# Two-layer mean-aggregation graph network followed by a fixed-capacity mixture of experts

A Trainium2 kernel in raw Bass, and a series of changes to it. Each change is traced through the code, then its result is given.

The kernel gives each engine its own instruction queue inside one block and orders them with counted semaphores. Both graph layers run over five tiles of 250 nodes: `sums` aggregates in PSUM banks 0 and 1, `products` applies the dense weights in banks 2 and 3, and `back` turns the rows into banks 4 and 5. In layer 2, `second` adds the residual and normalises each row, `gates` forms the gate logits, and a selection phase gives each of eight experts 187 slots. The expert phase streams weights through a four-slot ring: `load` fills `raw`, `high` writes the leading part `whi`, and `low` writes the remainder `wlo` in four pieces per chunk. Gathers, the two expert matrix products and an accumulating scatter follow, each behind its own count.

## The inputs

The reference program's inputs, by name, type and shape:

~~~text
x: float32 [1250, 512]
src: int32 [20000]
dst: int32 [20000]
L0_gnn_W1l: float32 [512, 512]
L0_gnn_b1: float32 [512]
L0_gnn_W1r: float32 [512, 512]
L0_gnn_W2l: float32 [512, 512]
L0_gnn_b2: float32 [512]
L0_gnn_W2r: float32 [512, 512]
L0_ffn_gate_w: float32 [8, 512]
L0_ffn_gate_b: float32 [8]
L0_ffn_w1: float32 [8, 512, 2048]
L0_ffn_b1: float32 [8, 2048]
L0_ffn_w2: float32 [8, 2048, 512]
L0_ffn_b2: float32 [8, 512]
~~~

## The kernel

This version passes the check below. Parts that the changes do not touch are left out, as marked.

~~~python
from contextlib import ExitStack
import concourse.bass as bass
from concourse import mybir
F32 = mybir.dt.float32
F32R = mybir.dt.float32r
F16 = mybir.dt.float16
BF16 = mybir.dt.bfloat16
I32 = mybir.dt.int32
ALU = mybir.AluOpType
ACT = mybir.ActivationFunctionType
AX = mybir.AxisListType
ds = bass.ds
N, D, E = 1250, 512, 20000
NE, HID, TOPK = 8, 2048, 2
CAP = int(1.2 * N / NE)
P = 128
BL = 125
NB = N // BL
TL = 2 * BL
NT = N // TL
KD = D // P
KH = HID // P
CH = 125
NCH = E // CH
UN = 4
NP = NCH // UN
HALF = NCH // 2
SRCW = 1254
BANKW = SRCW // 3
EPS = 1e-5
BITS = 3
CANDS = 2 ** BITS - 1
ROUNDS = 30 // BITS
HS = 94
HN = (HS, CAP - HS)
SLOTS = 2 * HS
EXACT = 4096
RING = 4
CHUNK = KD * D
MC = D // P
NC = HID // D
STEPS = (("up", 0), ("up", 1), ("down", 0), ("up", 2), ("down", 1), ("up", 3), ("down", 2), ("down", 3))
NS = len(STEPS)
AHEAD = RING - 1
PIECES = 4
LEAD = 2
LOWS = (2, 3, 5, 3, 5, 3, 5, 6)
assert len(LOWS) == NS and sum(LOWS) == PIECES * NS
BIG = 1000.0
class Chain:
    def __init__(self, eng, sem):
        self.eng, self.sem, self.n, self.calls = eng, sem, 0, 0
    def link(self, ins):
        self.n = self.n + 1
        self.calls += 1
        ins.then_inc(self.sem, 1)
        self.eng.wait_ge(self.sem, self.n)
    def enter(self, i, per):
        self.before = (self.n, self.calls)
        self.n = self.n + i * per
    def leave(self, count, per):
        n, calls = self.before
        assert self.calls - calls == per, (self.calls - calls, per)
        self.n = n + count * per
def gnn_moe(nc, x_in, src_in, dst_in, w1l, gb1, w1r, w2l, gb2, w2r, gate_w, gate_b, fw1, fb1, fw2, fb2, out):
    with ExitStack() as ctx:
        def sb(name, shape, dt=F32):
            return ctx.enter_context(nc.sbuf_tensor(name, shape, dt))
        def sem(name):
            return ctx.enter_context(nc.semaphore(name))
# ... lines 71 to 101 left out
        def g_sb(name, shape, dt=F32, stack=gnn):
            return stack.enter_context(nc.sbuf_tensor(name, shape, dt))
        with ExitStack() as view:
            x_sb = g_sb("x_sb", [P, NB, D], stack=view)
        CT = g_sb("CT", [P, NB, N], F32R)
# ... lines 107 to 117 left out
            def e_sb(name, shape, dt=F32):
                return g_sb(name, shape, dt, edge)
# ... lines 120 to 141 left out
        with ExitStack() as first:
            xh = g_sb("xh", [P, NB, D], F32R, first)
            xl = g_sb("xl", [P, NB, D], F32R, first)
            WA = g_sb("WA", [P, KD, D], stack=first)
# ... lines 146 to 191 left out
        psum = ctx.enter_context(nc.psum_tensor("banks", [P, 8, 512], F32))
        c_rows = nc.dram_tensor("c_rows", [N, N], F32, kind="Internal").ap()
        rows2 = nc.dram_tensor("xn2_rows", [N, D], F32, kind="Internal").ap()
# ... lines 195 to 290 left out
        added = sem("added")
        def cols(bank, k, width, parts=P, start=0):
            return psum[0:parts, bank, start:start + k * width].rearrange("p (k n) -> p k n", k=k)
        xrows = x_in.rearrange("(b p) d -> p b d", p=BL)
        block = ctx.enter_context(nc.Block())
        @block.sync
        def _(sp):
# ... lines 298 to 326 left out
            def full_C(layer, t):
                T = NT * layer + t
                for j in range(2):
                    if j == 0:
                        if not (isinstance(T, int) and T == 0):
                            sp.wait_ge(agg, 2 * T)
                        for par in range(2):
                            sp.wait_ge(c_saved[par], 16 * (NB // 2 + 1))
                    else:
                        sp.wait_ge(full_used, T + 1)
                    for b in range(NB):
                        sp.dma_start(CTfull[0:BL, b, :],
                                     c_rows[ds(t * TL + j * BL, BL), b * BL:(b + 1) * BL].rearrange("d s -> s d"),
                                     allow_slow_non_contiguous=True).then_inc(full_in, 16)
            with sp.If(largest > EXACT):
                full_C(0, 0)
                with sp.Fori(1, NT) as t:
                    full_C(0, t)
            sp.wait_ge(agg, 2 * NT)
            for i, a in enumerate((w2l, w2r)):
                sp.dma_start(WBraw[:, i], a.rearrange("(k p) n -> p k n", p=P)).then_inc(wb_loaded, 16)
            for j in range(2):
                sp.dma_start(x_res[0:BL, j, :], x_in[j * BL:(j + 1) * BL, :]).then_inc(res_in, 16)
            with sp.If(largest > EXACT):
                full_C(1, 0)
            def save(t):
                for j in range(2):
                    sp.wait_ge(x2_ready, 2 * t + j + 1)
                    sp.dma_start(out[ds(t * TL + j * BL, BL), :], x_res[0:BL, j, :]).then_inc(x2_saved, 16)
                for j in range(2):
                    sp.wait_ge(xn2_ready, 2 * t + j + 1)
                    sp.dma_start(rows2[ds(t * TL + j * BL, BL), :], xs[0:BL, j, :]).then_inc(xn2_saved[j], 16)
            with sp.Fori(0, NT - 1) as t:
                save(t)
                sp.wait_ge(x2_saved, 32 * (t + 1))
                for j in range(2):
                    sp.dma_start(x_res[0:BL, j, :], x_in[ds((t + 1) * TL + j * BL, BL), :]).then_inc(res_in, 16)
                with sp.If(largest > EXACT):
                    full_C(1, t + 1)
            save(NT - 1)
            def load(e, s):
                kind, c = STEPS[s]
                if kind == "up":
                    a = fw1[ds(e, 1), :, c * D:(c + 1) * D].rearrange("a (k p) n -> p (a k) n", p=P)
                else:
                    a = fw2[ds(e, 1), c * D:(c + 1) * D, :].rearrange("a (k p) n -> p (a k) n", p=P)
                sp.dma_start(raw[:, s % RING, :].rearrange("p (k n) -> p k n", k=KD), a).then_inc(raw_in[s % RING], 16)
            sp.wait_ge(dense, 2 * NT * 2)
            for s in range(RING):
                load(0, s)
            with sp.Fori(0, NE - 1) as e:
                for s in range(RING, NS + RING):
                    sp.wait_ge(lo_done, NS * e + s - RING + 1)
                    load(e + s // NS, s % NS)
            for s in range(RING, NS):
                sp.wait_ge(lo_done, NS * (NE - 1) + s - RING + 1)
                load(NE - 1, s)
            sp.wait_ge(x2_saved, 16 * NB)
        @block.gpsimd
        def _(pool):
# ... lines 387 to 412 left out
            for b in range(NB):
                pool.wait_ge(xs_copied, b + 1)
                g.tensor_tensor(xl[0:BL, b, :], xs[0:BL, b % 2, :], xh[0:BL, b, :].bitcast(F32),
                                ALU.subtract).then_inc(xl_done, 1)
            pool.wait_ge(w_high, 1)
            g.tensor_tensor(WAl[:], WAraw[:], WAh[:].bitcast(F32), ALU.subtract).then_inc(w_low, 1)
            for t in range(NT):
                pool.wait_ge(ht_high, t + 1)
                g.tensor_tensor(hTl[:], hT[:, :, t * TL:(t + 1) * TL], hTh[:].bitcast(F32),
                                ALU.subtract).then_inc(ht_low, 1)
            pool.wait_ge(dense, 2 * NT * 2)
            g.iota(digits[0:BL, ROUNDS - 1], pattern=[[1, CANDS], [0, NE]], base=1,
                   channel_multiplier=0).then_inc(digits_ready, 1)
            def gather(e):
                if e == 0:
                    pool.wait_ge(xn2_saved[0], 16 * NT)
                    pool.wait_ge(xn2_saved[1], 16 * NT)
                pool.wait_ge(idx_ready, e + 1)
                if e > 0:
                    pool.wait_ge(xg_tr, 2 * e)
                for h in range(2):
                    g.indirect_dma_start(out=xg[0:HN[h], h, :], out_offset=None, in_=rows2[:, :],
                                         in_offset=bass.IndirectOffsetOnAxis(ap=idx[0:HN[h], e, h:h + 1], axis=0),
                                         bounds_check=N - 1, oob_is_err=True).then_inc(gathered, 16)
            def scatter(e):
                for h in range(2):
                    pool.wait_ge(y_out, 2 * e + h + 1)
                    if e == 0 and h == 0:
                        pool.wait_ge(x2_saved, 16 * NB)
                    g.indirect_dma_start(out=out[:, :],
                                         out_offset=bass.IndirectOffsetOnAxis(ap=idx[0:HN[h], e, h:h + 1], axis=0),
                                         in_=yrow[0:HN[h], h, :], in_offset=None,
                                         bounds_check=N - 1, oob_is_err=True,
                                         compute_op=ALU.add).then_inc(added, 16)
            def free_rows(e):
                if e > 0:
                    pool.wait_ge(added, 32 * e)
                pool.sem_inc(yrow_free, 1)
            def rest(e, c):
                pool.wait_ge(ghi_done, NC * e + c + 1)
                g.tensor_tensor(gT[:, MC * c:MC * (c + 1), 1, :], gf[:, c % 2],
                                gT[:, MC * c:MC * (c + 1), 0, :].bitcast(F32), ALU.subtract).then_inc(glo_done, 1)
            def slots(e):
                pool.wait_ge(place_ready, 1)
                pool.wait_ge(list_in, e)
                for b in range(NB):
                    one = g.tensor_scalar(slotof[0:BL, b, :], iota[0:BL, 0:SLOTS], place[0:BL, e, b:b + 1], None,
                                          ALU.is_equal)
                one.then_inc(slot_ready, 1)
            gather(0)
            for e in range(NE):
                if e + 1 < NE:
                    slots(e + 1)
                rest(e, 0)
                if e > 0:
                    free_rows(e - 1)
                rest(e, 1)
                if e > 0:
                    scatter(e - 1)
# ... lines 472 to 476 left out
            scatter(NE - 1)
            pool.wait_ge(added, 32 * NE)
        NCONST = 13
        @block.vector
        def _(dve):
# ... lines 482 to 500 left out
            v.tensor_scalar(fe[0:NB, 2:3], fe[0:NB, 0:1], BIG, None, ALU.add)
            v.tensor_scalar(fe[0:NB, 3:4], fe[0:NB, 1:2], 1.0, None, ALU.add).then_inc(fe_ready, 1)
            dve.wait_ge(fe_tr, 1)
            own.link(v.tensor_copy(row[0:1, 0:2, :], cols(2, 2, NB, 1)))
# ... lines 505 to 517 left out
            v.tensor_copy(b2T, psum[:, 3, 2 * P:2 * P + NE * KD])
            v.tensor_copy(gateT[:], cols(4, KD, NE)).then_inc(small_out, 1)
            dve.wait_ge(x_loaded, 16)
            for b in range(NB):
# ... lines 522 to 530 left out
            with dve.Fori(0, NB) as b:
# ... lines 532 to 534 left out
                with dve.Fori(first, end) as i:
                    for j in range(UN):
# ... lines 537 to 539 left out
                        v.tensor_scalar(onesrc[0:CH, j, :], iota[0:CH, :], edgeT[0:CH, 0, ds(UN * i + j, 1)],
                                        None, ALU.is_equal).then_inc(onehot, 1)
            dve.wait_ge(c_free, NB + 1)
            own.link(v.tensor_scalar(rcnt[0:BL], cnt[0:BL], 1.0, None, ALU.max))
# ... lines 544 to 556 left out
            def mean(layer, t):
                T = NT * layer + t
                for h in range(2):
# ... lines 560 to 567 left out
                    v.tensor_tensor(meanTl[:, 2 * h:2 * h + 2, :], meanS[:], meanTh[:, 2 * h:2 * h + 2, :].bitcast(F32),
                                    ALU.subtract).then_inc(mean_done, 1)
            def keep_T(t):
                dve.wait_ge(out_done, KD * (t + 1))
                v.tensor_copy(hT[:, :, ds(t * TL, TL)], outS[:]).then_inc(ht_done, 1)
            def rows_rest(t):
                for j in range(2):
                    dve.wait_ge(h1_high, 2 * t + j + 1)
                    b = ds(2 * t + j, 1)
                    v.tensor_tensor(h1l[0:BL, b, :].rearrange("p a d -> p (a d)"), psum[0:BL, 4 + j, :],
                                    h1h[0:BL, b, :].rearrange("p a d -> p (a d)").bitcast(F32),
                                    ALU.subtract).then_inc(nat_free, 1)
            dve.wait_ge(w_low, 1)
            mean(0, 0)
# ... lines 582 to 585 left out
                rows_rest(t - 1)
                keep_T(t)
                own.leave(NT - 1, 4)
            rows_rest(NT - 1)
            for i, (lead, rest) in enumerate(((WBrh, WBrl), (WBlh, WBll))):
                dve.wait_ge(w_high, i + 2)
                v.tensor_tensor(rest[:], WBraw[:, 1 - i], lead[:].bitcast(F32), ALU.subtract).then_inc(w_low, 1)
            def gate_add(t):
                dve.wait_ge(logit, t + 1)
                v.tensor_tensor(logits[0:BL, ds(2 * t, 2), :], cols(7, 2, NE, BL),
                                gateb[0:BL].unsqueeze(1).to_broadcast([BL, 2, NE]), ALU.add).then_inc(logit_used, 1)
            def second(t, later):
                T = NT + t
                dve.wait_ge(res_in, 32 * (t + 1))
                for j in range(2):
                    dve.wait_ge(nat, 2 * T + j + 1)
                    v.tensor_tensor(x_res[0:BL, j, :], x_res[0:BL, j, :], psum[0:BL, 4 + j, :],
                                    ALU.add).then_inc(x2_ready, 1)
                for j in range(2):
                    dve.wait_ge(x2_ready, 2 * t + j + 1)
                    v.bn_stats(stats[0:BL, j, :], x_res[0:BL, j, :])
                dve.drain()
                for j in range(2):
                    v.bn_aggr(mv[0:BL, j, :], stats[0:BL, j, :])
                dve.drain()
                v.tensor_copy(sd[0:BL, 0:2], mv[0:BL, 0:2, 1]).then_inc(var_ready, 1)
                dve.wait_ge(sd2_ready, t + 1)
                own.link(v.reciprocal(sd[0:BL, 0:2], sd[0:BL, 0:2]))
                for j in range(2):
                    if later:
                        dve.wait_ge(g_tr, 2 * t + j - 1)
                        dve.wait_ge(xn2_saved[j], 16 * t)
                    v.tensor_scalar(xs[0:BL, j, :], x_res[0:BL, j, :], mv[0:BL, j, 0:1], sd[0:BL, j:j + 1],
                                    ALU.subtract, ALU.mult).then_inc(xn2_ready, 1)
            mean(1, 0)
            mean(1, 1)
# ... lines 622 to 635 left out
            gate_add(NT - 1)
            dve.wait_ge(logit_used, NT)
            def per_token(a):
                return a.unsqueeze(2).to_broadcast([BL, NB, NE])
            own.link(v.tensor_reduce(red[0:BL], logits[0:BL], AX.X, ALU.max))
            v.tensor_tensor(prob[0:BL], logits[0:BL], per_token(red[0:BL]), ALU.subtract).then_inc(soft_in, 1)
            dve.wait_ge(soft_out, 1)
            own.link(v.tensor_reduce(red[0:BL], logits[0:BL], AX.X, ALU.add))
# ... lines 644 to 656 left out
            UR = 5
# ... lines 658 to 675 left out
            def per_expert(a):
                return a.unsqueeze(2).to_broadcast([BL, NE, NB])
            def so_far(bank, n):
                dve.wait_ge(pick_sum, n)
                own.link(v.tensor_copy(blocks[0:BL, 0], cols(bank, NE, NB, BL)))
                own.link(v.tensor_tensor_scan(flat(runs[0:BL]), flat(blocks[0:BL, 1]), flat(blocks[0:BL, 0]), 0.0,
                                              ALU.mult, ALU.add))
                own.link(v.tensor_tensor(runs[0:BL], runs[0:BL], blocks[0:BL, 0], ALU.subtract))
                own.link(v.tensor_tensor(runs[0:BL], runs[0:BL], cols(bank + 1, NE, NB, BL), ALU.add))
            def flat(a):
                return a.rearrange("p e b -> p (e b)")
# ... lines 687 to 698 left out
            own.link(v.tensor_tensor(place[0:BL], runs[0:BL], chosen[0:BL], ALU.mult))
            v.tensor_scalar(place[0:BL], place[0:BL], -1.0, None, ALU.add).then_inc(place_ready, 1)
            def lists(e):
                dve.wait_ge(list_in, e + 1)
                own.link(v.tensor_copy(list5[0:HS], cols(6, 2, 5, HS)))
                own.link(v.scalar_tensor_tensor(idxf[0:HS], list5[0:HS, :, 0], float(BL), list5[0:HS, :, 1],
                                                ALU.mult, ALU.add))
                v.tensor_copy(idx[0:HS, ds(e, 1), :].rearrange("p a h -> p (a h)"), idxf[0:HS])
                own.link(v.tensor_tensor(list5[0:HS, :, 2], list5[0:HS, :, 2], list5[0:HS, :, 3], ALU.add))
                v.tensor_tensor(wsl[0:HS, ds(e, 1), :].rearrange("p a h -> p (a h)"), list5[0:HS, :, 2],
                                list5[0:HS, :, 4], ALU.add).then_inc(idx_ready, 1)
            def rows_rest(e):
                for h in range(2):
                    hi, lo = (xgT[:, :, i, h * HS:h * HS + HN[h]] for i in range(2))
                    dve.wait_ge(xg_high, 2 * e + h + 1)
                    v.tensor_tensor(lo, cols(6 + h, KD, HN[h]), hi.bitcast(F32), ALU.subtract).then_inc(xg_out, 1)
            def low(q, s, k):
                if k == 0:
                    dve.wait_ge(hi_done, q + 1)
                piece = ds(k * CHUNK // PIECES, CHUNK // PIECES)
                one = v.tensor_tensor(wlo[:, s % RING, piece], raw[:, s % RING, piece],
                                      whi[:, s % RING, piece].bitcast(F32), ALU.subtract)
                if k == PIECES - 1:
                    one.then_inc(lo_done, 1)
            def join(o, bank):
                return v.tensor_reduce(o, psum[:, bank, 0:2 * SLOTS].rearrange("p (h n) -> p n h", h=2), AX.X, ALU.add)
            def out_T(e):
                dve.wait_ge(down_used, NC * (e + 1))
                dve.wait_ge(yT_done, KD * (e + 1))
                for d in range(KD):
                    join(yS[:, d, :], 2 + d).then_inc(yS_done, 1)
# ... lines 730 to 732 left out
            for k in range(3):
# ... lines 734 to 736 left out
                else:
                    own.link(one)
                if k < 2:
                    own.link(v.tensor_tensor(wsel[0:BL], wsel[0:BL], tok5[0:BL, :, :, 2 + k], ALU.subtract))
            dve.wait_ge(place_ready, 1)
            for b in range(NB):
                one = v.tensor_scalar(slotof[0:BL, b, :], iota[0:BL, 0:SLOTS], place[0:BL, 0, b:b + 1], None,
                                      ALU.is_equal)
            one.then_inc(slot_ready, 1)
            for s in range(LEAD):
                for k in range(PIECES):
                    low(s, s, k)
            lists(0)
            rows_rest(0)
            def expert(e, first=False, last=False):
                n = LEAD * PIECES
                for s, (kind, c) in enumerate(STEPS):
                    todo = [p for p in range(n, n + LOWS[s]) if not (last and p >= NS * PIECES)]
                    n += LOWS[s]
                    if s == 0 and not first:
                        out_T(e - 1)
                    for k in range(MC if kind == "up" else 0):
                        m = MC * c + k
                        dve.wait_ge(tile_in, KH * e + m + 1)
                        if k == 0:
                            dve.wait_ge(glo_done, NC * e + c + 1)
                        join(gf[:, c % 2, k, :], m % 2).then_inc(tile_out, 1)
                        if todo:
                            p = todo.pop(0)
                            low(NS * e + p // PIECES, p // PIECES, p % PIECES)
                    for p in todo:
                        low(NS * e + p // PIECES, p // PIECES, p % PIECES)
                    if s == 4 and not last:
                        lists(e + 1)
                    if s == 7 and not last:
                        rows_rest(e + 1)
# ... lines 773 to 780 left out
        def _(act):
# ... lines 782 to 797 left out
            def norm(b, j, i):
                act.wait_ge(x_again[j], 16 * (i + 1))
                act.wait_ge(xs_tr, b + 1)
                act.wait_ge(xl_done, b + 1)
                col = [a[0:BL, ds(b, 1)] for a in (sd, shift)]
                s.activation(xs[0:BL, j, :], x_raw[0:BL, j, :], ACT.Identity, bias=col[1], scale=col[0]).then_inc(xs_ready, 1)
                act.wait_ge(xs_ready, b + 1)
                s.activation(xh[0:BL, ds(b, 1), :].rearrange("p a d -> p (a d)"), xs[0:BL, j, :],
                             ACT.Copy).then_inc(xs_copied, 1)
            def norm_T(b):
                act.wait_ge(xs_tr, b + 3)
                s.activation(hT[:, :, ds(b * BL, BL)], cols(6, KD, BL), ACT.Copy).then_inc(xs_out, 1)
            def take(b, par, i):
                act.wait_ge(c_ready, b + 1)
                act.wait_ge(c_saved[par], 16 * (i + 1))
                s.activation(counts[par][0:BL].rearrange("p (k n) -> p k n", k=3),
                             psum[0:BL, 0:3, 0:BANKW], ACT.Copy,
                             accum_out=cnt[0:BL, ds(b, 1)]).then_inc(c_free, 1)
            def turned(b):
                for g in range(3):
                    k = min(4, NB - 4 * g)
                    act.wait_ge(ct_tr, 3 * b + g + 1)
                    s.activation(CT[0:BL, 4 * g:4 * g + k, ds(b * BL, BL)],
                                 cols(3 + g, k, BL, BL), ACT.Copy).then_inc(ct_free, 1)
            norm(0, 0, 0)
            act.wait_ge(wa_loaded, 32)
            s.activation(WAh[:], WAraw[:], ACT.Copy).then_inc(w_high, 1)
            take(0, 0, 0)
            with act.Fori(0, NB // 2 - 1) as i:
# ... lines 827 to 830 left out
                norm(2 * i + 2, 0, i + 1)
                take(2 * i + 2, 0, i + 1)
                turned(2 * i + 1)
                norm_T(2 * i + 1)
            norm(NB - 1, 1, NB // 2 - 1)
            take(NB - 1, 1, NB // 2 - 1)
            for b in (NB - 2, NB - 1):
                turned(b)
                norm_T(b)
            def out_cols(layer, t):
                T = NT * layer + t
                if not (isinstance(T, int) and T == 0):
                    act.wait_ge(nat, 2 * T)
                    act.wait_ge(ht_done, t if layer == 0 else NT)
                for d in range(KD):
                    act.wait_ge(dense, 2 * T + d // 2 + 1)
                    s.activation(outS[:, d, :], psum[:, 2 + d // 2, (d % 2) * TL:(d % 2 + 1) * TL],
                                 ACT.Relu if layer == 0 else ACT.Identity,
                                 bias=gbT[:, layer, d:d + 1]).then_inc(out_done, 1)
            act.wait_ge(small_out, 1)
            for par in range(2):
                act.wait_ge(c_saved[par], 16 * (NB // 2 + 1))
            def rows_lead(t):
                for j in range(2):
                    act.wait_ge(nat, 2 * t + j + 1)
                    s.activation(h1h[0:BL, ds(2 * t + j, 1), :].rearrange("p a d -> p (a d)"), psum[0:BL, 4 + j, :],
                                 ACT.Copy).then_inc(h1_high, 1)
            out_cols(0, 0)
            with act.Fori(1, NT) as t:
                rows_lead(t - 1)
                out_cols(0, t)
            rows_lead(NT - 1)
            def gate_cols(t):
                for j in range(2):
                    act.wait_ge(g_tr, 2 * t + j + 1)
                    s.activation(xT2[:, j], cols(6, KD, BL), ACT.Copy).then_inc(g_out, 1)
            def spread(t):
                act.wait_ge(var_ready, t + 1)
                s.activation(sd[0:BL, 0:2], sd[0:BL, 0:2], ACT.Sqrt, bias=eps[0:BL]).then_inc(sd2_ready, 1)
            act.wait_ge(wb_loaded, 32)
            for i, lead in enumerate((WBrh, WBlh)):
                s.activation(lead[:], WBraw[:, 1 - i], ACT.Copy).then_inc(w_high, 1)
            act.wait_ge(ht_done, NT)
            def tile_lead(t):
                act.wait_ge(dense, 2 * (NT + t))
                s.activation(hTh[:], hT[:, :, ds(t * TL, TL)], ACT.Copy).then_inc(ht_high, 1)
            tile_lead(0)
            out_cols(1, 0)
            tile_lead(1)
            spread(0)
            out_cols(1, 1)
            with act.Fori(2, NT) as t:
                tile_lead(t)
                gate_cols(t - 2)
                spread(t - 1)
                out_cols(1, t)
            gate_cols(NT - 2)
            spread(NT - 1)
            gate_cols(NT - 1)
            act.wait_ge(soft_in, 1)
            s.activation(logits[0:BL], prob[0:BL], ACT.Exp).then_inc(soft_out, 1)
            def high(e, k, fresh):
                act.wait_ge(raw_in[k % RING], 16 * ((NS // RING) * e + k // RING + 1))
                if not fresh:
                    kind, c = STEPS[(k - RING) % NS]
                    e_then = e if k >= RING else e - 1
                    if kind == "up":
                        act.wait_ge(tile_in, KH * e_then + MC * (c + 1))
                    else:
                        act.wait_ge(down_used, NC * e_then + c + 1)
                s.activation(whi[:, k % RING], raw[:, k % RING], ACT.Copy).then_inc(hi_done, 1)
            def out_T(e):
                act.wait_ge(y_tr, 2 * (e + 1))
                for d in range(KD):
                    act.wait_ge(yS_done, KD * e + d + 1)
                    s.activation(yT[:, d, :], yS[:, d, :], ACT.Identity,
                                 bias=b2T[:, ds(KD * e + d, 1)]).then_inc(yT_done, 1)
            def rows_high(e):
                for h in range(2):
                    act.wait_ge(xg_tr, 2 * e + h + 1)
                    s.activation(xgT[:, :, 0, h * HS:h * HS + HN[h]], cols(6 + h, KD, HN[h]),
                                 ACT.Copy).then_inc(xg_high, 1)
            def weigh(e):
                for h in range(2):
                    act.wait_ge(y_tr, 2 * e + h + 3)
                    act.wait_ge(yrow_free, e + 1)
                    s.activation(yrow[0:HN[h], h, :], psum[0:HN[h], 6 + h, :], ACT.Copy,
                                 scale=wsl[0:HN[h], ds(e, 1), h:h + 1].rearrange("p a h -> p (a h)")).then_inc(y_out, 1)
            for k in range(AHEAD):
                high(0, k, True)
            rows_high(0)
            def expert(e, first=False, last=False):
                if not first:
                    out_T(e - 1)
                for k, (kind, c) in enumerate(STEPS):
                    ahead = k + AHEAD
                    if not (last and ahead >= NS):
                        high(e, ahead, first and ahead < RING)
                    if k == 2 and not first:
                        weigh(e - 1)
                    if k == 7 and not last:
                        rows_high(e + 1)
                    for i in range(MC if kind == "up" else 0):
                        m = MC * c + i
                        act.wait_ge(tile_out, KH * e + m + 3)
                        s.activation(gf[:, c % 2, i, :], gf[:, c % 2, i, :], ACT.Gelu,
                                     bias=b1T[:, ds(KH * e + m, 1)]).then_inc(gelu_done, 1)
                    if kind == "up":
                        act.wait_ge(gelu_done, KH * e + MC * (c + 1))
                        if not first:
                            act.wait_ge(down_used, NC * (e - 1) + c + 1)
                        s.activation(gT[:, MC * c:MC * (c + 1), 0, :], gf[:, c % 2], ACT.Copy).then_inc(ghi_done, 1)
            expert(0, first=True)
            with act.Fori(1, NE - 1) as e:
# ... lines 945 to 949 left out
        def _(pe):
            mm = nc.tensor.matmul
            def tr(o, i, k):
                return nc.tensor.transpose(o, i, ident[0:k, 0:k])
            pe.sem_inc(onehot_used, UN)
# ... lines 955 to 980 left out
            def count(b):
# ... lines 982 to 999 left out
                last.then_inc(c_ready, 1)
            def turn(b, par):
                pe.wait_ge(c_free, b + 2)
                for g in range(3):
# ... lines 1004 to 1023 left out
            pe.wait_ge(most_ready, 1)
            tr(psum[0:1, 7, 0:BL], most[0:BL], BL).then_inc(most_tr, 1)
            pe.wait_ge(diag_ready, 1)
            pe.wait_ge(ct_free, 3 * NB + 3)
            pe.wait_ge(xs_out, NB + 1)
            for h in range(3):
                k = min(4, NB - 4 * h)
                mm(psum[:, 4 + h, 0:k * BL], ones[0:BL, :], diag[0:BL, 4 * h:4 * h + k, :].rearrange("p b n -> p (b n)"),
                   start=True, stop=True).then_inc(rc_tr, 1)
            pe.wait_ge(most_out, 1)
            largest = pe.value_load(mosti[0:1, 0:1], min_val=0, max_val=E)
            pe.wait_ge(xl_done, NB + 2)
            pe.wait_ge(wa_loaded, 32)
            pe.wait_ge(w_low, 1)
            def sums(layer, t):
                T = NT * layer + t
                parts = (xh, xl) if layer == 0 else (h1h, h1l)
                with pe.If(largest <= EXACT):
                    for d in range(KD):
                        if d == 0 and not (isinstance(T, int) and T == 0):
                            pe.wait_ge(mean_done, 2 * T)
                        for sblk in range(NB):
                            for i, h in enumerate(parts):
                                last = mm(psum[:, d // 2, (d % 2) * TL:(d % 2 + 1) * TL],
                                          h[0:BL, sblk, d * P:(d + 1) * P], CT[0:BL, sblk, ds(t * TL, TL)],
                                          start=(sblk == 0 and i == 0), stop=(sblk == NB - 1 and i == 1))
                        if d % 2:
                            last.then_inc(agg, 1)
                with pe.Else():
                    if not (isinstance(T, int) and T == 0):
                        pe.wait_ge(mean_done, 2 * T)
                    for j in range(2):
                        pe.wait_ge(full_in, 16 * NB * (2 * T + j + 1))
                        for d in range(KD):
                            for sblk in range(NB):
                                for i, h in enumerate(parts):
                                    last = mm(psum[:, d // 2, (d % 2) * TL + j * BL:(d % 2) * TL + (j + 1) * BL],
                                              h[0:BL, sblk, d * P:(d + 1) * P].bitcast(F32), CTfull[0:BL, sblk, :],
                                              start=(sblk == 0 and i == 0), stop=(sblk == NB - 1 and i == 1))
                            if j == 1 and d % 2:
                                last.then_inc(agg, 1)
                            if j == 0 and d == KD - 1:
                                last.then_inc(full_used, 1)
            def three_passes(o, wh, wl, xh_, xl_, start, stop):
                mm(o, wl, xh_, start=start, stop=False)
                mm(o, wh, xl_, start=False, stop=False)
                return mm(o, wh, xh_, start=False, stop=stop)
            def products(layer, t):
                T = NT * layer + t
                if not (isinstance(T, int) and T == 0):
                    pe.wait_ge(out_done, KD * T)
                if layer == 1:
                    pe.wait_ge(ht_low, t + 1)
                for d in range(KD):
                    o = psum[:, 2 + d // 2, (d % 2) * TL:(d % 2 + 1) * TL]
                    cut = slice(d * P, (d + 1) * P)
                    for k in range(KD):
                        if layer == 0:
                            mm(o, WA[:, k, cut], hT[:, k, ds(t * TL, TL)], start=(k == 0), stop=False)
                        else:
                            three_passes(o, WBrh[:, k, cut], WBrl[:, k, cut], hTh[:, k, :], hTl[:, k, :], k == 0, False)
                    if d == 0:
                        pe.wait_ge(mean_done, 2 * T + 2)
                    lead, rest = (WAh, WAl) if layer == 0 else (WBlh, WBll)
                    for k in range(KD):
                        last = three_passes(o, lead[:, k, cut], rest[:, k, cut], meanTh[:, k, :], meanTl[:, k, :],
                                            False, k == KD - 1)
                    if d % 2:
                        last.then_inc(dense, 1)
            def back(layer, t):
                T = NT * layer + t
                pe.wait_ge(out_done, KD * (T + 1))
                for j in range(2):
                    if layer == 0:
                        pe.wait_ge(nat_free, 2 * t + j + 1)
                    elif not (isinstance(t, int) and t == 0):
                        pe.wait_ge(x2_ready, 2 * t + j - 1)
                    for k in range(KD):
                        last = tr(psum[0:BL, 4 + j, k * P:(k + 1) * P], outS[:, k, j * BL:(j + 1) * BL], P)
                    last.then_inc(nat, 1)
            sums(0, 0)
            products(0, 0)
            with pe.Fori(1, NT) as t:
                sums(0, t)
                back(0, t - 1)
                products(0, t)
            back(0, NT - 1)
            pe.wait_ge(nat_free, NB + 2)
            pe.wait_ge(ht_done, NT)
            def gates(t, first):
                for j in range(2):
                    pe.wait_ge(xn2_ready, 2 * t + j + 1)
                    if not (first and j == 0):
                        pe.wait_ge(g_out, 2 * t + j)
                    for k in range(KD):
                        last = tr(psum[:, 6, k * BL:(k + 1) * BL], xs[0:BL, j, k * P:(k + 1) * P], BL)
                    last.then_inc(g_tr, 1)
                if not first:
                    pe.wait_ge(logit_used, t)
                for j in range(2):
                    pe.wait_ge(g_out, 2 * t + j + 1)
                    for k in range(KD):
                        last = mm(psum[0:BL, 7, j * NE:(j + 1) * NE], xT2[:, j, k, :], gateT[:, k, :],
                                  start=(k == 0), stop=(k == KD - 1))
                last.then_inc(logit, 1)
            sums(1, 0)
            pe.wait_ge(w_low, 3)
            products(1, 0)
            sums(1, 1)
            back(1, 0)
            products(1, 1)
            gates(0, True)
            with pe.Fori(2, NT) as t:
                sums(1, t)
                back(1, t - 1)
                products(1, t)
                gates(t - 1, False)
            back(1, NT - 1)
            gates(NT - 1, False)
            with pe.Fori(0, ROUNDS) as r:
                pe.wait_ge(over_ready, r + 1)
                mm(psum[0:BL, 0, 0:CANDS * NE], onesb[0:BL, 0:BL], overs[0:BL].rearrange("p j e -> p (j e)"),
                   start=True, stop=True).then_inc(over_sum, 1)
            def sums_up(bank, a):
                flat = a[0:BL].rearrange("p e b -> p (e b)")
                mm(psum[0:BL, bank, 0:NE * NB], onesb[0:BL, 0:BL], flat, start=True, stop=True)
                mm(psum[0:BL, bank + 1, 0:NE * NB], upto[0:BL, 0:BL], flat, start=True, stop=True).then_inc(pick_sum, 1)
            pe.wait_ge(pick_ready, 1)
            mm(psum[0:BL, 1, 0:NE * NB], onesb[0:BL, 0:BL], above[0:BL].rearrange("p e b -> p (e b)"), start=True, stop=True)
            sums_up(2, equal)
            pe.wait_ge(pick_ready, 2)
            sums_up(4, chosen)
            def lists(e):
                pe.wait_ge(slot_ready, e + 1)
                if isinstance(e, int) and e == 0:
                    pe.wait_ge(tok5_ready, 1)
                for h in range(2):
                    for b in range(NB):
                        one = mm(psum[0:HS, 6, 5 * h:5 * h + 5], slotof[0:BL, b, h * HS:(h + 1) * HS],
                                 tok5[0:BL, b, ds(e, 1), :].rearrange("p a w -> p (a w)"),
                                 start=(b == 0), stop=(b == NB - 1))
                one.then_inc(list_in, 1)
            def rows_T(e):
                pe.wait_ge(gathered, 32 * (e + 1))
                for h in range(2):
                    for k in range(KD):
                        one = tr(psum[:, 6 + h, k * HN[h]:(k + 1) * HN[h]], xg[0:HN[h], h, k * P:(k + 1) * P], HN[h])
                    one.then_inc(xg_tr, 1)
            def rows_back(e):
                pe.wait_ge(yT_done, KD * (e + 2))
                for h in range(2):
                    for k in range(KD):
                        one = tr(psum[0:HN[h], 6 + h, k * P:(k + 1) * P], yT[:, k, h * HS:h * HS + HN[h]], P)
                    one.then_inc(y_tr, 1)
            def three(bank, w, x, start, stop):
# ... lines 1179 to 1185 left out
                return one
            def expert(e, first=False, last=False):
                for s, (kind, c) in enumerate(STEPS):
                    wh, wl = (a[:, s % RING, :].rearrange("p (k n) -> p k n", k=KD) for a in (whi, wlo))
                    pe.wait_ge(lo_done, NS * e + s + 1)
                    if kind == "up":
                        if s == 0:
                            pe.wait_ge(xg_out, 2 * e + 2)
                        for i in range(MC):
                            m = MC * c + i
                            pe.wait_ge(tile_out, KH * e + m + 1)
                            for k in range(KD):
                                one = three(m % 2, (wh[:, k, i * P:(i + 1) * P], wl[:, k, i * P:(i + 1) * P]),
                                            xgT[:, k], k == 0, k == KD - 1)
                            one.then_inc(tile_in, 1)
                    else:
                        pe.wait_ge(glo_done, NC * e + c + 3)
                        if c == 0 and not first:
                            pe.wait_ge(yS_done, KD * e)
                        for i in range(MC):
                            m = MC * c + i
                            for d in range(KD):
                                one = three(2 + d, (wh[:, i, d * P:(d + 1) * P], wl[:, i, d * P:(d + 1) * P]),
                                            gT[:, m], m == 0, m == KH - 1)
                        one.then_inc(down_used, 1)
                    if s == 1 and not first:
                        rows_back(e - 1)
                    if s == 3 and not last:
                        if not first:
                            pe.wait_ge(y_out, 2 * e)
                        lists(e + 1)
                    if s == 6 and not last:
                        pe.wait_ge(idx_ready, e + 2)
                        rows_T(e + 1)
# ... lines 1220 to 1228 left out
_INS = ['x', 'src', 'dst', 'L0_gnn_W1l', 'L0_gnn_b1', 'L0_gnn_W1r', 'L0_gnn_W2l', 'L0_gnn_b2', 'L0_gnn_W2r',
        'L0_ffn_gate_w', 'L0_ffn_gate_b', 'L0_ffn_w1', 'L0_ffn_b1', 'L0_ffn_w2', 'L0_ffn_b2']
_OUTS = [((N, D), 'float32')]
def kernel(**inputs):
# ... lines 1233 to 1238 left out
    for name in _INS:
        a = _np.ascontiguousarray(inputs[name])
        arrays[f"in_{name}_dram"] = a
        args.append(nc.dram_tensor(f"in_{name}_dram", a.shape, _mybir.dt.from_np(a.dtype), kind="ExternalInput").ap())
    for i, (shape, dtype) in enumerate(_OUTS):
        dt = _mybir.dt.from_np(_np.dtype(dtype))
        args.append(nc.dram_tensor(f"out_{i}_dram", shape, dt, kind="ExternalOutput").ap())
# ... lines 1246 to 1250 left out
~~~

## The check

Each version is built for the chip and then run in the instruction-level simulator with its race detector on. The run must end, and the outputs must be finite and agree with the reference within bounds. A version can fail by a data race (a PSUM bank conflict among them), a semaphore race, a deadlock, NaN or inf, wrong values, a read of memory that it has not written, or a refusal by the build. The simulator fills memory that was never written with NaN and refuses most reads of bytes that still belong to an earlier tile.

## Change 1, to the kernel above

This one passes the check and is taken as given; a later change starts from it.

~~~diff
--- before.py
+++ after.py
@@ -592,7 +592,7 @@
                 v.tensor_tensor(rest[:], WBraw[:, 1 - i], lead[:].bitcast(F32), ALU.subtract).then_inc(w_low, 1)
             def gate_add(t):
                 dve.wait_ge(logit, t + 1)
-                v.tensor_tensor(logits[0:BL, ds(2 * t, 2), :], cols(7, 2, NE, BL),
+                v.tensor_tensor(logits[0:BL, ds(2 * t, 2), :], cols(4, 2, NE, BL),
                                 gateb[0:BL].unsqueeze(1).to_broadcast([BL, 2, NE]), ALU.add).then_inc(logit_used, 1)
             def second(t, later):
                 T = NT + t
@@ -837,12 +837,18 @@
             for b in (NB - 2, NB - 1):
                 turned(b)
                 norm_T(b)
-            def out_cols(layer, t):
+            def gate_cols(t):
+                for j in range(2):
+                    act.wait_ge(g_tr, 2 * t + j + 1)
+                    s.activation(xT2[:, j], cols(6 + j, KD, BL), ACT.Copy).then_inc(g_out, 1)
+            def out_cols(layer, t, turn=None):
                 T = NT * layer + t
                 if not (isinstance(T, int) and T == 0):
                     act.wait_ge(nat, 2 * T)
                     act.wait_ge(ht_done, t if layer == 0 else NT)
                 for d in range(KD):
+                    if d == KD // 2 and turn is not None:
+                        gate_cols(turn)
                     act.wait_ge(dense, 2 * T + d // 2 + 1)
                     s.activation(outS[:, d, :], psum[:, 2 + d // 2, (d % 2) * TL:(d % 2 + 1) * TL],
                                  ACT.Relu if layer == 0 else ACT.Identity,
@@ -860,10 +866,6 @@
                 rows_lead(t - 1)
                 out_cols(0, t)
             rows_lead(NT - 1)
-            def gate_cols(t):
-                for j in range(2):
-                    act.wait_ge(g_tr, 2 * t + j + 1)
-                    s.activation(xT2[:, j], cols(6, KD, BL), ACT.Copy).then_inc(g_out, 1)
             def spread(t):
                 act.wait_ge(var_ready, t + 1)
                 s.activation(sd[0:BL, 0:2], sd[0:BL, 0:2], ACT.Sqrt, bias=eps[0:BL]).then_inc(sd2_ready, 1)
@@ -1064,11 +1066,19 @@
                                 last.then_inc(agg, 1)
                             if j == 0 and d == KD - 1:
                                 last.then_inc(full_used, 1)
+            def rows_T(t):
+                for j in range(2):
+                    pe.wait_ge(xn2_ready, 2 * t + j + 1)
+                    if not (isinstance(t, int) and t == 0):
+                        pe.wait_ge(g_out, 2 * t + j - 1)
+                    for k in range(KD):
+                        last = tr(psum[:, 6 + j, k * BL:(k + 1) * BL], xs[0:BL, j, k * P:(k + 1) * P], BL)
+                    last.then_inc(g_tr, 1)
             def three_passes(o, wh, wl, xh_, xl_, start, stop):
                 mm(o, wl, xh_, start=start, stop=False)
                 mm(o, wh, xl_, start=False, stop=False)
                 return mm(o, wh, xh_, start=False, stop=stop)
-            def products(layer, t):
+            def products(layer, t, turn=None):
                 T = NT * layer + t
                 if not (isinstance(T, int) and T == 0):
                     pe.wait_ge(out_done, KD * T)
@@ -1090,6 +1100,8 @@
                                             False, k == KD - 1)
                     if d % 2:
                         last.then_inc(dense, 1)
+                    if d == KD - 2 and turn is not None:
+                        rows_T(turn)
             def back(layer, t):
                 T = NT * layer + t
                 pe.wait_ge(out_done, KD * (T + 1))
@@ -1098,6 +1110,8 @@
                         pe.wait_ge(nat_free, 2 * t + j + 1)
                     elif not (isinstance(t, int) and t == 0):
                         pe.wait_ge(x2_ready, 2 * t + j - 1)
+                        if j == 0:
+                            pe.wait_ge(logit_used, t)
                     for k in range(KD):
                         last = tr(psum[0:BL, 4 + j, k * P:(k + 1) * P], outS[:, k, j * BL:(j + 1) * BL], P)
                     last.then_inc(nat, 1)
@@ -1110,20 +1124,11 @@
             back(0, NT - 1)
             pe.wait_ge(nat_free, NB + 2)
             pe.wait_ge(ht_done, NT)
-            def gates(t, first):
-                for j in range(2):
-                    pe.wait_ge(xn2_ready, 2 * t + j + 1)
-                    if not (first and j == 0):
-                        pe.wait_ge(g_out, 2 * t + j)
-                    for k in range(KD):
-                        last = tr(psum[:, 6, k * BL:(k + 1) * BL], xs[0:BL, j, k * P:(k + 1) * P], BL)
-                    last.then_inc(g_tr, 1)
-                if not first:
-                    pe.wait_ge(logit_used, t)
+            def gates(t):
                 for j in range(2):
                     pe.wait_ge(g_out, 2 * t + j + 1)
                     for k in range(KD):
-                        last = mm(psum[0:BL, 7, j * NE:(j + 1) * NE], xT2[:, j, k, :], gateT[:, k, :],
+                        last = mm(psum[0:BL, 4, j * NE:(j + 1) * NE], xT2[:, j, k, :], gateT[:, k, :],
                                   start=(k == 0), stop=(k == KD - 1))
                 last.then_inc(logit, 1)
             sums(1, 0)
@@ -1131,15 +1136,16 @@
             products(1, 0)
             sums(1, 1)
             back(1, 0)
-            products(1, 1)
-            gates(0, True)
+            products(1, 1, turn=0)
+            gates(0)
             with pe.Fori(2, NT) as t:
                 sums(1, t)
                 back(1, t - 1)
-                products(1, t)
-                gates(t - 1, False)
+                products(1, t, turn=t - 1)
+                gates(t - 1)
             back(1, NT - 1)
-            gates(NT - 1, False)
+            rows_T(NT - 1)
+            gates(NT - 1)
             with pe.Fori(0, ROUNDS) as r:
                 pe.wait_ge(over_ready, r + 1)
                 mm(psum[0:BL, 0, 0:CANDS * NE], onesb[0:BL, 0:BL], overs[0:BL].rearrange("p j e -> p (j e)"),
~~~

## Change 2, to the kernel above

~~~diff
--- before.py
+++ after.py
@@ -361,8 +361,6 @@
                 sp.wait_ge(x2_saved, 32 * (t + 1))
                 for j in range(2):
                     sp.dma_start(x_res[0:BL, j, :], x_in[ds((t + 1) * TL + j * BL, BL), :]).then_inc(res_in, 16)
-                with sp.If(largest > EXACT):
-                    full_C(1, t + 1)
             save(NT - 1)
             def load(e, s):
                 kind, c = STEPS[s]
@@ -459,6 +457,9 @@
                     one = g.tensor_scalar(slotof[0:BL, b, :], iota[0:BL, 0:SLOTS], place[0:BL, e, b:b + 1], None,
                                           ALU.is_equal)
                 one.then_inc(slot_ready, 1)
+            for c in range(LEAD):
+                pool.wait_ge(hi_done, c + 1)
+                g.tensor_tensor(wlo[:, c], raw[:, c], whi[:, c].bitcast(F32), ALU.subtract).then_inc(lo_done, 1)
             gather(0)
             for e in range(NE):
                 if e + 1 < NE:
~~~

The sync queue's loop no longer calls `full_C(1, t + 1)`, and the gpsimd queue gains a loop computing the first `LEAD` chunks of `wlo` and incrementing `lo_done`. Two things are to be checked: whether every `full_in` count that `sums` may wait for in layer 1 is still reached, and whether each `wlo` chunk has one writer and one `lo_done` increment.

Each `full_C` issues 20 transfers of 16, or 320 counts. The layer-0 calls and `full_C(1, 0)` remain, so `full_in` ends at 6 × 320 = 1920. The `Else` branch of `sums(1, 1)` asks for 16 × 10 × 13 = 2080 and would never pass. That fault needs `largest` above 4096. At or below it, `sums` takes the `If` branch, waits for no `full_in`, and the queues reach the expert phase, where the other fault lies.

The vector queue keeps `low(s, s, k)` for s below `LEAD`, so chunks 0 and 1 of `wlo` have two writers and `lo_done` gains four counts for two chunks. Gpsimd finishes chunk 0 behind `hi_done` 1 and raises `lo_done` to 1. The sync loop at s = 4 waits for exactly 1 and issues `load(0, 4)`, an `fw2` slice, into `raw[:, 0, :]`, taking `raw_in[0]` to 32.

Vector's `low(0, 0, k)` stands behind ten `slotof` passes and waits only for `hi_done` 1, which vouches for `raw_in[0]` at 16. Nothing orders its read of `raw` slot 0 against the refill. This race precedes the doubly written `wlo`, because each subtraction reads `raw` before it writes.

Verdict: it fails with a data race.

Result: the version failed with a data race.

~~~text
RaceCondition: Single-core race (core 0)
READ(raw) without proper synchronization with prior op WRITE(raw) that updates raw_in0 to 32, but this READ only waited on raw_in0 >= 16. The prior op is SDMA packets on HWDGE queue of SP (qSPDynamicHW) engines 0,1,2,3,4,5,6,7,8,9,10,11,12,13,14,15 (#67 on engine 0).
Prior Instruction I-386 :  SP DMACopy out=[dt.float32@raw_set:[[8192, 128], [512, 4], [1, 512]], R64[SP_bcreg0_lo:SP_bcreg0_hi]] in=[dt.float32@in_L0_ffn_w2_dram_set:R[SP_tmp_384][[512, 128], [65536, 4], [1, 512]], R64[SP_bcreg0_lo:SP_bcreg0_hi]] queue=qSPDynamicHW mode=Copy oob_is_err=True cce_op=AluOpType.bypass single_packet=False ant_dge_precooked=True  update:S[raw_in0]+=16
[cut]
~~~

## Change 3, on top of change 1

~~~diff
--- before.py
+++ after.py
@@ -459,6 +459,9 @@
                     one = g.tensor_scalar(slotof[0:BL, b, :], iota[0:BL, 0:SLOTS], place[0:BL, e, b:b + 1], None,
                                           ALU.is_equal)
                 one.then_inc(slot_ready, 1)
+            for c in range(LEAD):
+                pool.wait_ge(hi_done, c + 1)
+                g.tensor_tensor(wlo[:, c], raw[:, c], whi[:, c].bitcast(F32), ALU.subtract).then_inc(lo_done, 1)
             gather(0)
             for e in range(NE):
                 if e + 1 < NE:
@@ -743,9 +746,6 @@
                 one = v.tensor_scalar(slotof[0:BL, b, :], iota[0:BL, 0:SLOTS], place[0:BL, 0, b:b + 1], None,
                                       ALU.is_equal)
             one.then_inc(slot_ready, 1)
-            for s in range(LEAD):
-                for k in range(PIECES):
-                    low(s, s, k)
             lists(0)
             rows_rest(0)
             def expert(e, first=False, last=False):
@@ -880,13 +880,11 @@
             out_cols(1, 0)
             tile_lead(1)
             spread(0)
-            out_cols(1, 1)
+            out_cols(1, 1, turn=0)
             with act.Fori(2, NT) as t:
                 tile_lead(t)
-                gate_cols(t - 2)
                 spread(t - 1)
-                out_cols(1, t)
-            gate_cols(NT - 2)
+                out_cols(1, t, turn=t - 1)
             spread(NT - 1)
             gate_cols(NT - 1)
             act.wait_ge(soft_in, 1)
@@ -1045,6 +1043,8 @@
                         if d == 0 and not (isinstance(T, int) and T == 0):
                             pe.wait_ge(mean_done, 2 * T)
                         for sblk in range(NB):
+                            if layer == 1 and isinstance(t, int) and t == 0 and d == 0 and sblk >= NB - 2:
+                                pe.wait_ge(nat_free, sblk + 3)
                             for i, h in enumerate(parts):
                                 last = mm(psum[:, d // 2, (d % 2) * TL:(d % 2 + 1) * TL],
                                           h[0:BL, sblk, d * P:(d + 1) * P], CT[0:BL, sblk, ds(t * TL, TL)],
@@ -1054,6 +1054,8 @@
                 with pe.Else():
                     if not (isinstance(T, int) and T == 0):
                         pe.wait_ge(mean_done, 2 * T)
+                    if layer == 1 and isinstance(t, int) and t == 0:
+                        pe.wait_ge(nat_free, NB + 2)
                     for j in range(2):
                         pe.wait_ge(full_in, 16 * NB * (2 * T + j + 1))
                         for d in range(KD):
@@ -1122,8 +1124,7 @@
                 back(0, t - 1)
                 products(0, t)
             back(0, NT - 1)
-            pe.wait_ge(nat_free, NB + 2)
-            pe.wait_ge(ht_done, NT)
+            pe.wait_ge(nat_free, NB)
             def gates(t):
                 for j in range(2):
                     pe.wait_ge(g_out, 2 * t + j + 1)
~~~

The first `LEAD` chunks of `wlo` move from vector to gpsimd, `gate_cols` runs inside `out_cols`, and the tensor queue's `nat_free` wait is split, its `ht_done` wait dropped. Two things are to be checked: whether the remaining waits order every layer-1 read of `h1h` and `h1l` after its write, and whether `lo_done`, incremented by two engines, still counts chunks in the order its waiters assume.

`rows_rest` raises `nat_free` after writing an `h1l` block, and it waits for `h1_high` first, so `h1h` is covered too. Two counts precede it, since `back(0, 0)` waits for 1 and 2 and `rows_rest(0)` needs that `back`. Block b therefore stands at b + 3. `pe.wait_ge(nat_free, NB)` covers blocks 0 to 7. In the `If` branch blocks 8 and 9 wait for 11 and 12 at d = 0, and the `Else` branch waits for 12. Layer 1 reads `hTh` and `hTl` behind `ht_low`, and `tile_lead(0)` follows `act.wait_ge(ht_done, NT)`.

Each gpsimd core takes instructions in order, so `lo_done` 1 means chunk 0. Vector starts at piece 8 and finishes chunk 2 with piece 11, in step 1 behind `tile_in` 6. The tensor queue made that tile after waiting for `lo_done` 2, when only gpsimd had counted. Vector's count is the third, as the waiters assume.

`gate_cols(t - 1)` waits for `g_tr` from `rows_T(t - 1)`, which already stood ahead of the d = 3 group that `out_cols` awaits next, and `spread(t - 1)` precedes it.

Verdict: it passes the check.

Result: the version passed the check.

## Change 4, on top of change 3

~~~diff
--- before.py
+++ after.py
@@ -595,7 +595,7 @@
                 v.tensor_tensor(rest[:], WBraw[:, 1 - i], lead[:].bitcast(F32), ALU.subtract).then_inc(w_low, 1)
             def gate_add(t):
                 dve.wait_ge(logit, t + 1)
-                v.tensor_tensor(logits[0:BL, ds(2 * t, 2), :], cols(4, 2, NE, BL),
+                v.tensor_tensor(logits[0:BL, ds(2 * t, 2), :], cols(7, 2, NE, BL),
                                 gateb[0:BL].unsqueeze(1).to_broadcast([BL, 2, NE]), ALU.add).then_inc(logit_used, 1)
             def second(t, later):
                 T = NT + t
@@ -746,6 +746,9 @@
                 one = v.tensor_scalar(slotof[0:BL, b, :], iota[0:BL, 0:SLOTS], place[0:BL, 0, b:b + 1], None,
                                       ALU.is_equal)
             one.then_inc(slot_ready, 1)
+            for s in range(LEAD):
+                for k in range(PIECES):
+                    low(s, s, k)
             lists(0)
             rows_rest(0)
             def expert(e, first=False, last=False):
~~~

The change makes `gate_add` read its logits from bank 7 and puts the vector queue's loop of `low` calls over the first `LEAD` chunks back. Two things are to be checked: whether `gate_add` reads the bank that the matmuls in `gates` write, and whether each of those chunks of `wlo` is written by one engine and counted once in `lo_done`.

`gates` writes logits to `psum[0:BL, 4, ...]`, while `gate_add` now reads `psum[0:125, 7, 0:16]`. Bank 7 was filled by `rows_T` at j = 1 with transposed rows, so the words are written but are features. `logit` follows that write and the scalar copy out of it. `back(1, t + 1)` waits for `logit_used` before bank 7 is written again. The read is ordered and finite, so this fault is silent until the outputs are compared.

In the version it starts from, gpsimd computes `wlo` chunks 0 and 1 and raises `lo_done` once for each. The returned loop makes vector compute both again, giving two writers and four counts for two chunks. Gpsimd's first count satisfies the sync wait at s = 4, which is 8 × 0 + 4 - 4 + 1 = 1. Then `load(0, 4)` overwrites `raw[:, 0, :]` with an `fw2` slice and takes `raw_in[0]` to 32.

Vector's `low(0, 0, k)` waits for `hi_done` 1 alone, which reaches back through `high` only to `raw_in[0]` 16. Its read of `raw` slot 0 is unordered against that refill. This race comes in the expert phase, before any output can be compared.

Verdict: it fails with a data race.

Result: the version failed with a data race.

~~~text
RaceCondition: Single-core race (core 0)
READ(raw) without proper synchronization with prior op WRITE(raw) that updates raw_in0 to 32, but this READ only waited on raw_in0 >= 16. The prior op is SDMA packets on HWDGE queue of SP (qSPDynamicHW) engines 0,1,2,3,4,5,6,7,8,9,10,11,12,13,14,15 (#67 on engine 0).
Prior Instruction I-500 :  SP DMACopy out=[dt.float32@raw_set:[[8192, 128], [512, 4], [1, 512]], R64[SP_bcreg0_lo:SP_bcreg0_hi]] in=[dt.float32@in_L0_ffn_w2_dram_set:R[SP_tmp_498][[512, 128], [65536, 4], [1, 512]], R64[SP_bcreg0_lo:SP_bcreg0_hi]] queue=qSPDynamicHW mode=Copy oob_is_err=True cce_op=AluOpType.bypass single_packet=False ant_dge_precooked=True  update:S[raw_in0]+=16
[cut]
~~~

## Change 5, on top of change 3

~~~diff
--- before.py
+++ after.py
@@ -34,7 +34,7 @@
 HS = 94
 HN = (HS, CAP - HS)
 SLOTS = 2 * HS
-EXACT = 4096
+EXACT = 0
 RING = 4
 CHUNK = KD * D
 MC = D // P
@@ -357,12 +357,12 @@
                     sp.wait_ge(xn2_ready, 2 * t + j + 1)
                     sp.dma_start(rows2[ds(t * TL + j * BL, BL), :], xs[0:BL, j, :]).then_inc(xn2_saved[j], 16)
             with sp.Fori(0, NT - 1) as t:
+                with sp.If(largest > EXACT):
+                    full_C(1, t + 1)
                 save(t)
                 sp.wait_ge(x2_saved, 32 * (t + 1))
                 for j in range(2):
                     sp.dma_start(x_res[0:BL, j, :], x_in[ds((t + 1) * TL + j * BL, BL), :]).then_inc(res_in, 16)
-                with sp.If(largest > EXACT):
-                    full_C(1, t + 1)
             save(NT - 1)
             def load(e, s):
                 kind, c = STEPS[s]
@@ -866,6 +866,10 @@
                 rows_lead(t - 1)
                 out_cols(0, t)
             rows_lead(NT - 1)
+            def gate_cols(t):
+                for j in range(2):
+                    act.wait_ge(g_tr, 2 * t + j + 1)
+                    s.activation(xT2[:, j], cols(6, KD, BL), ACT.Copy).then_inc(g_out, 1)
             def spread(t):
                 act.wait_ge(var_ready, t + 1)
                 s.activation(sd[0:BL, 0:2], sd[0:BL, 0:2], ACT.Sqrt, bias=eps[0:BL]).then_inc(sd2_ready, 1)
@@ -880,11 +884,13 @@
             out_cols(1, 0)
             tile_lead(1)
             spread(0)
-            out_cols(1, 1, turn=0)
+            out_cols(1, 1)
             with act.Fori(2, NT) as t:
                 tile_lead(t)
+                gate_cols(t - 2)
                 spread(t - 1)
-                out_cols(1, t, turn=t - 1)
+                out_cols(1, t)
+            gate_cols(NT - 2)
             spread(NT - 1)
             gate_cols(NT - 1)
             act.wait_ge(soft_in, 1)
@@ -1043,8 +1049,6 @@
                         if d == 0 and not (isinstance(T, int) and T == 0):
                             pe.wait_ge(mean_done, 2 * T)
                         for sblk in range(NB):
-                            if layer == 1 and isinstance(t, int) and t == 0 and d == 0 and sblk >= NB - 2:
-                                pe.wait_ge(nat_free, sblk + 3)
                             for i, h in enumerate(parts):
                                 last = mm(psum[:, d // 2, (d % 2) * TL:(d % 2 + 1) * TL],
                                           h[0:BL, sblk, d * P:(d + 1) * P], CT[0:BL, sblk, ds(t * TL, TL)],
~~~

`EXACT` becomes 0, `full_C(1, t + 1)` moves ahead of `save(t)`, `gate_cols` is redefined with bank 6 and called outside `out_cols`, and the `nat_free` waits leave the `If` branch of `sums`. Two things are to be checked: whether the sync queue's `full_C` calls and the `Else` branch of `sums` advance without a circular wait, and whether `gate_cols` reads the banks `rows_T` writes.

With `EXACT` at 0 any positive `largest` takes the `Else` branch. `full_C(1, 0)` is issued before the loop. It feeds `sums(1, 0)`, which takes `agg` to 12. `full_C(1, 1)` waits for `agg` 12 and `full_used` 7 and now precedes `save(0)`. `save(0)` needs `x2_ready` from `second(0)` and so `back(1, 0)`, which follows `sums(1, 1)` on the tensor queue, so the transfers come before the wait that depends on them. Later tiles repeat this, and no circle closes. The `nat_free` waits removed from the `If` branch belong to a path that a positive `largest` skips.

`rows_T(t)` puts half j of the tile in `psum[:, 6 + j, ...]`. The redefined `gate_cols` reads `cols(6, KD, BL)` for both halves. At j = 1 it waits for `g_tr` 2t + 2, then copies bank 6, still holding half 0, into `xT2[:, 1]`. `gates(t)` waits for `g_out` 2t + 2 before any later `rows_T`, so no race arises.

The logits of each tile's second 125 rows are those of its first 125. Experts choose and weight those rows by another row's scores, so the output is finite but wrong.

Verdict: it gives wrong values.

Result: the version gave wrong values.

~~~text
output 0 (1250, 512): relative error 1.234e-01 (under 2e-2 is asked for); farthest at (131, 8): 1.7470165491104126 for -0.22304466366767883
~~~
